# A change to a kernel

A Trainium2 kernel in raw Bass. Each change is traced through the code before it is run; then its result is given, and at the end why.

## The inputs

From the reference program:

~~~python
kernel_name = 'mk_macaron_d2_jaxref_r8_4db2c9'
~~~

The reference program's inputs, by name, type and shape:

~~~text
L0_attn_hidden_states: float32 [2, 1024, 512]
L0_attn_qkv_w: float32 [12288, 512]
L0_attn_out_w: float32 [512, 4096]
L0_attn_gate_w: float32 [4096, 512]
L0_attn_norm_w: float32 [4096]
L0_ffn_W_base: float32 [512, 512]
L0_ffn_b_base: float32 [512]
L0_ffn_W_gate: float32 [8, 512]
L0_ffn_A: float32 [8, 16, 512]
L0_ffn_B: float32 [8, 512, 16]
L1_attn_wq: float32 [512, 512]
L1_attn_bq: float32 [512]
L1_attn_wk: float32 [512, 128]
L1_attn_bk: float32 [128]
L1_attn_wv: float32 [512, 128]
L1_attn_bv: float32 [128]
L1_ffn_Wq: float32 [64, 512]
L1_ffn_Wr: float32 [48, 64]
L1_ffn_aux_keys: float32 [128, 64]
L1_ffn_aux_values: float32 [128, 512]
L1_ffn_Wvd: float32 [32, 512]
L1_ffn_Wvu: float32 [512, 32]
L1_ffn_Wu1: float32 [128, 512]
L1_ffn_bu1: float32 [128]
L1_ffn_Wu2: float32 [1, 128]
L1_ffn_bu2: float32 [1]
L1_ffn_gate_w1: float32 []
L1_ffn_gate_bias: float32 []
L1_ffn_log_rel: float32 [128]
~~~

## The kernel

This version passes the check below. Parts that the changes do not touch are left out, as marked.

~~~python
from contextlib import ExitStack
import numpy as np
import concourse.bass as bass
from concourse import mybir
# ... lines 5 to 10 stand in the diff
P = 128
D = 512
KC = D // P
NT = 16
T = NT * P
B = 2
# ... lines 17 to 22 stand in the diff
GT = T // G
CH = GT // P
BOT, RDIM, NSLOT, VB = 64, 48, 128, 32
H, KV, HD = 32, 8, 16
REP = H // KV
QK = H + KV
NSPLIT = 6
KS = NSPLIT * HD
HALF = P // 2
VW = 32
SENTINEL, TAKEN, TAKEN_LINE = -3.0e38, -3.3e38, -3.2e38
LOW = -1.0e30
GELU_SCALE = float(np.sqrt(2.0 / np.pi))
def fixed_below(value, n):
    return type(value) is int and value < n
class Chain:
    def __init__(self, eng, sem):
        self.eng, self.sem, self.n, self.base = eng, sem, 0, 0
    def beside(self, ins):
        self.n += 1
        ins.then_inc(self.sem, 1)
    def __call__(self, ins):
        self.n += 1
        ins.then_inc(self.sem, 1)
        self.eng.wait_ge(self.sem, self.base + self.n)
def apart(eng, sem):
    eng.sem_inc(sem, 1)
def looped(chains, eng, start, stop, steps, body):
    (chain,) = chains if chains else (None,)
    with eng.Fori(start, stop) as i:
# ... lines 53 to 61 left out
def program(nc, a, out):
    ctx = ExitStack()
    with ctx:
        def sb(name, shape, dt=F32, where=ctx):
            return where.enter_context(nc.sbuf_tensor(name, shape, dt))
        sems = {}
        def sem(name):
            if name not in sems:
                sems[name] = ctx.enter_context(nc.semaphore(name))
            return sems[name]
        psum = ctx.enter_context(nc.psum_tensor("psum", [P, 8, 512], F32))
        bank = [psum[:, i, :] for i in range(8)]
# ... lines 74 to 76 left out
        ones = sb("ones", [P, P])
# ... lines 78 to 88 left out
        x_dram = nc.dram_tensor("x_kept", [NT, P, D], F32, kind="Internal").ap()
# ... lines 90 to 142 left out
        rope = sb("rope", [P, TB, 2, HD], where=actx)
        qkb = sb("qkb", [P, 2, QK, HD], where=actx)
        rot = sb("rot", [P, 2, QK, HD], where=actx)
        rg = sb("rg", [P, 2, 2, 384], where=actx)
        pr = sb("pr", [P, 2, 2, NSLOT], where=actx)
        prt = sb("prt", [P, 2, 2, NSLOT], where=actx)
        gc = sb("gc", [P, 2, 2, P], where=actx)
        gt = sb("gt", [P, 2, 2, P], where=actx)
        gg = sb("gg", [P, 2, P], where=actx)
        actx.close()
        rec = sb("rec", [P, 4, 2, 2], where=tctx)
        qs = sb("qs", [P, 2, TB, 2, KS], BF16, where=tctx)
        ks = sb("ks", [P, TB, KS], BF16, where=tctx)
        qst = sb("qst", [P, 4, 2, TB * P], BF16, where=tctx)
        kst = sb("kst", [P, 2, TB * P], BF16, where=tctx)
        qup = sb("qup", [P, 2, 2, TB * P], BF16, where=tctx)
        kup = sb("kup", [P, 2, TB * P // 2], BF16, where=tctx)
        vst = sb("vst", [P, 2, TB, VW], where=tctx)
        pp = sb("pp", [P, 8, 512], where=tctx)
        m1 = sb("m1", [P, 2, TB], where=tctx)
        nm = sb("nm", [P, 2, 2 * TB], BF16, where=tctx)
        nmt = sb("nmt", [4 * TB, P], BF16, where=tctx)
        pvs = xb[:, 1, :]
        qr = xb[:, 0, 0:2 * TB * HD].rearrange("p (t j d) -> p t j d", t=TB, j=2)
        kr = xn[:, 0, 0:TB * HD].rearrange("p (t d) -> p t d", t=TB)
        osb = sb("osb", [P, 512], where=tctx)
        oo = sb("oo", [P, 2, 4, 2, HD], where=tctx)
        tctx.close()
        lctx = ExitStack()
        l_xn = sb("l_xn", [P, 2, D], where=lctx)
# ... lines 173 to 184 stand in the diff
        dt_tab = sb("dt_tab", [P, 2, P], where=lctx)
        kdec = sb("kdec", [P, LH], where=lctx)
        bdec = sb("bdec", [P, LH], where=lctx)
        nwh = sb("nwh", [P, LH], where=lctx)
        qT = sb("qT", [P, 2, GT], where=lctx)
        kvt = sb("kvt", [P, 2, CH, 2, P], where=lctx)
        kT = sb("kT", [P, GT], where=lctx)
        gate = sb("gate", [P, GT], where=lctx)
        qd = sb("qd", [P, GT], where=lctx)
        ktok = sb("ktok", [P, GT], where=lctx)
        sc = sb("sc", [P, GT], where=lctx)
        kvs = sb("kvs", [P, CH, P], where=lctx)
        at = sb("at", [P, GT], where=lctx)
        at2 = sb("at2", [P, GT], where=lctx)
        y1 = sb("y1", [P, GT], where=lctx)
        y_hi = sb("y_hi", [P, GT], F32R, where=lctx)
        y_lo = sb("y_lo", [P, GT], F32R, where=lctx)
        rnorm = sb("rnorm", [P, NT], where=lctx)
        lctx.close()
        PHASES = ["ffn_a", "lin", "ffn_b", "mem_a", "att", "mem_b"]
        phase_done = {p: sem(f"{p}_done") for p in PHASES}
        x_loaded, consts_loaded = sem("x_loaded"), sem("consts_loaded")
        pe_steps, act_steps = sem("pe_steps"), sem("act_steps")
        dve_steps, pool_steps = sem("dve_steps"), sem("pool_steps")
        RAISED = {}
        for what in ("bn", "xn", "xt", "xhi", "xlo"):
            RAISED[what] = {p: NT for p in PHASES}
        for what in ("ve", "sd", "norm"):
            RAISED[what] = {p: 1 for p in PHASES}
        RAISED["used"] = {"ffn_a": NT // 2, "ffn_b": NT // 2, "mem_a": NT // 2, "att": NT, "mem_b": NT // 2}
# ... lines 215 to 228 left out
        def enter(eng, phase):
            if before(phase) is not None:
# ... lines 231 to 242 left out
        def stats_dve(dve, chain, phase):
# ... lines 244 to 246 left out
            chain(dve.tensor_tensor(d[:, :], stats[:, :, 1], stats[:, :, 4], ALU.subtract))
# ... lines 248 to 252 left out
            chain(dve.reciprocal(rstd[:, :], rstd[:, :]))
# ... lines 254 to 262 left out
        def norm_dve(dve, phase, t, s, first, buf=None):
            buf = xn if buf is None else buf
            if not first:
                dve.wait_ge(sem("xt"), past(phase, "xt") + t - 1)
            dve.tensor_scalar(buf[:, s, :], x[:, t, :], rstd[:, bass.ds(t, 1)], nmr[:, bass.ds(t, 1)],
                              ALU.mult, ALU.add).then_inc(sem("xn"), 1)
        def norm_act(act, t, s):
            act.activation(xn[:, s, :], x[:, t, :], ACT.Identity, scale=rstd[:, bass.ds(t, 1)],
                           bias=nmr[:, bass.ds(t, 1)]).then_inc(sem("xn"), 1)
# ... lines 272 to 275 left out
        def transpose_pe(pe, phase, t, s, first, ps, buf=None):
            buf = xn if buf is None else buf
# ... lines 278 to 283 left out
        def hi_act(act, phase, t, s, used, ps, xh=None):
            xh = xt_hi if xh is None else xh
            act.wait_ge(sem("xt"), past(phase, "xt") + t + 1)
            if used is not None:
                act.wait_ge(sem("used"), past(phase, "used") + used)
            act.activation(xh[:, s, :, :], ps[:, :].rearrange("p (k n) -> p k n", k=KC), ACT.Copy)\
               .then_inc(sem("xhi"), 1)
        def lo_dve(dve, phase, t, s, ps, xh=None, xl=None):
            xh, xl = (xt_hi, xt_lo) if xh is None else (xh, xl)
            dve.wait_ge(sem("xhi"), past(phase, "xhi") + t + 1)
            dve.tensor_tensor(xl[:, s, :, :], ps[:, :].rearrange("p (k n) -> p k n", k=KC),
                              xh[:, s, :, :].bitcast(F32), ALU.subtract).then_inc(sem("xlo"), 1)
        def product_pe(pe, ps, s, hi, lo, c0, c1_, xh=None, xl=None, stop=True):
            xh, xl = (xt_hi, xt_lo) if xh is None else (xh, xl)
# ... lines 298 to 304 left out
        def exists(n, limit):
            return type(n) is not int or 0 <= n < limit
# ... lines 307 to 373 left out
        def ffn_act(act, phase):
            def pair(q, r):
# ... lines 376 to 379 left out
                if exists(q, NP):
# ... lines 381 to 385 left out
                    act.activation(hwt[:, :, :], FFN_H[:, 0:2 * P].rearrange("p (s n) -> p s n", s=2), ACT.Copy)\
# ... lines 387 to 395 left out
        def ffn_dve(dve, chain, phase):
            def route(q, r):
# ... lines 398 to 400 left out
                apart(dve, sem("apart_dve"))
                chain.beside(dve.max(top[:, 0, :], lg[:, 0, 0:8]))
                chain(dve.max(top[:, 1, :], lg[:, 1, 0:8]))
                dve.tensor_tensor(lgm[:, :, :], lg[:, :, 0:8], top[:, :, 0:1].to_broadcast([P, 2, 8]), ALU.subtract)\
                   .then_inc(sem("lg"), 1)
                chain(dve.tensor_copy(rep[:, :, 0:2], top[:, :, 0:2]))
                apart(dve, sem("apart_dve"))
# ... lines 408 to 413 left out
                chain(dve.tensor_reduce(rsum[:, 0, :], rw[:, :, :], AX, ALU.add))
                chain(dve.reciprocal(rsum[:, 1, :], rsum[:, 0, :]))
# ... lines 416 to 439 left out
                    los_dve(dve, phase, q + 1, 1 - r)
                if exists(q, NP):
                    route(q, r)
                if exists(q - 1, NP):
                    next_stats(q - 1)
            pairs(dve, chain, 2 * 11, pair)
            dve.wait_ge(sem("x"), past(phase, "x") + NT)
            dve.sem_inc(phase_done[phase], 1)
        QQ, KK, VV, GG = range(4)
        PJ = bank[0]
        PKV = [bank[1], bank[2]]
        TS, KVP, ATP = bank[3], bank[4], bank[5]
        OUTP = [bank[6], bank[7]]
        SLOTS = LH * G
        KINDS = ["q", "k", "v", "g", "o"]
        FIRST_TILES = [0, 1, 2, 3]
        TILES_IN = {(0, QQ): [4], (0, KK): [5], (0, VV): [6, 7],
                    (1, QQ): [8, 9], (1, KK): [10, 11, 12], (1, VV): [13, 14, 15]}
        def tiles_in(k, kind):
            return TILES_IN.get((k, kind), []) if type(k) is int else []
        def c_(c):
            return slice(c * P, (c + 1) * P)
        def heads(eng, chain, steps, slot):
            def head(h, first):
                for g in range(G):
                    slot(4 * h + g, h, g, h if g >= 1 else h - 1, h if g >= 2 else h - 1,
                         not first or g >= 1, not first or g >= 2, True)
            head(0, True)
            looped([chain] if chain else [], eng, 1, LH, steps, lambda h: head(h, False))
# ... lines 469 to 478 stand in the diff
                for w, xs in ((w_hi, xa_hi), (w_hi, xa_lo), (w_lo, xa_hi)):
                    for k in range(KC):
                        last = pe.matmul(PJ[:, :], w[:, kind, k, :], xs[:, k, g * GT:(g + 1) * GT],
                                         start=(n == 0), stop=(n == 3 * KC - 1))
                        n += 1
                last.then_inc(sem(f"proj_{KINDS[kind]}"), 1)
            def project_kv(half, h, g, between=None):
                if half == 0:
                    pe.wait_ge(sem("w_lo_k"), h + 1)
                    pe.wait_ge(sem("w_lo_v"), h + 1)
                for c in (0, 1):
                    t0 = g * GT + (2 * half + c) * P
                    n = 0
                    for xs, w in ((xa_hi, w_hi), (xa_lo, w_hi), (xa_hi, w_lo)):
                        for k in range(KC):
                            last = pe.matmul(PKV[half][:, c * 256:(c + 1) * 256].rearrange("p (a n) -> p a n", a=2),
                                             xs[:, k, t0:t0 + P], w[:, KK:VV + 1, k, :],
                                             start=(n == 0), stop=(n == 3 * KC - 1))
                            n += 1
                            if between and n % 6 == 2:
                                between(2 * c + n // 6)
                last.then_inc(sem("proj_kv"), 1)
            def turned(k, kind):
                later = tiles_in(k, kind)
                return (lambda n: turn(later[n]) if n < len(later) else None) if later else None
            def slot(k, h, g, h1, h2, has1, has2, has0):
                r, r1 = g % 2, (g + 1) % 2
                m, g1 = k - 1, (g - 1) % G
                if has0:
                    if has2:
                        pe.wait_ge(sem("act_g"), k - 1)
                    if fixed_below(h, 1):
                        pe.wait_ge(sem("xlo"), past("lin", "xlo") + CH * (g + 1))
                    project(QQ, h, g)
                    for t in tiles_in(k, QQ):
                        turn(t)
                if has1:
                    pe.wait_ge(sem("act_kv"), 2 * (m + 1))
                    if has2:
                        pe.wait_ge(sem("masked"), m)
                    for c in range(CH):
                        mm = pe.transpose(TS[:, c_(c)], kvt[:, r1, c, 0, :], ident[:, :])
                    mm.then_inc(sem("tr_k"), 1)
                if has0:
                    project_kv(0, h, g, turned(k, KK))
                if has1:
# ... lines 525 to 530 stand in the diff
                    pe.wait_ge(sem("kT_ready"), m + 1)
                    pe.wait_ge(sem("act_q"), m + 1)
                    for c in range(CH):
                        mm = pe.matmul(TS[:, c_(c)], kT[:, c_(c)], qT[:, r1, c_(c)], start=True, stop=True)
                    mm.then_inc(sem("score_ps"), 1)
                if has2:
                    pe.wait_ge(sem("w_lo_o"), h2 + 1)
                    pe.wait_ge(sem("y_lo_ready"), k - 1)
                def output(c):
                    u = 4 * (k - 2) + c
                    if fixed_below(u, 2):
                        pe.wait_ge(sem("xlo"), past("lin", "xlo") + NT)
                    if not fixed_below(u, 2):
                        pe.wait_ge(sem("acc_done"), u - 1)
                    for n, (l, w) in enumerate(((y_hi, ow_hi), (y_hi, ow_lo), (y_lo, ow_hi))):
                        mm = pe.matmul(OUTP[c % 2][:, :], l[:, c_(c)], w[:, :], start=(n == 0), stop=(n == 2))
                    mm.then_inc(sem("out_ps"), 1)
                if has0:
                    project_kv(1, h, g, output if has2 else turned(k, VV))
                elif has2:
                    for c in range(CH):
                        output(c)
                if has1:
                    if has0:
                        pe.wait_ge(sem("act_q"), k + 1)
                    else:
                        pe.wait_ge(sem("act_g"), k - 1)
                    project(GG, h1, g1)
                    pe.wait_ge(sem("masked"), m + 1)
                    pe.wait_ge(sem("qd_ready"), m + 1)
                    pe.wait_ge(sem("kv_ready"), m + 1)
                    if has2:
                        pe.wait_ge(sem("at_ready"), m)
                    for c in range(CH):
                        state = (c - 1) % CH if c or g1 % 2 else None
                        pe.matmul(ATP[:, c_(c)], kvt[:, r1, c, 1, :], sc[:, c_(c)], start=True, stop=state is None)
                        if state is not None:
                            mm = pe.matmul(ATP[:, c_(c)], kvs[:, state, :], qd[:, c_(c)], start=False, stop=True)
                    mm.then_inc(sem("at_ps"), 1)
            heads(pe, None, 0, slot)
            pe.wait_ge(sem("sq_done"), SLOTS)
            pe.wait_ge(sem("act_g"), SLOTS)
            for t in range(NT):
                mm = pe.matmul(bank[0][:, 2 * t:2 * t + 2], sq[:, t * P:(t + 1) * P], ones[:, 0:2],
                               start=True, stop=True)
            mm.then_inc(sem("ss_ps"), 1)
        def lin_act(act):
            stats_act(act, "lin")
# ... lines 579 to 585 stand in the diff
                if h is not None:
                    over, times = {4: ("out_ps", 4 * G), KK: ("proj_kv", 2 * G), VV: ("proj_kv", 2 * G)}.get(
                        kind, (f"proj_{KINDS[kind]}", G))
                    act.wait_ge(sem(over), times * (h + 1))
                if kind == 4:
# ... lines 591 to 597 stand in the diff
                whi(kind, 0, None)
            def slot(k, h, g, h1, h2, has1, has2, has0):
                r, r1 = g % 2, (g + 1) % 2
                m = k - 1
                more = has0 and not (type(h) is int and h == LH)
                if has0:
                    for t in tiles_in(k, QQ):
                        hi(t)
                    act.wait_ge(sem("proj_q"), k + 1)
# ... lines 607 to 613 stand in the diff
                    act.wait_ge(sem("tr_k"), m + 1)
                    if has2:
                        act.wait_ge(sem("score_ps"), m)
                    act.activation(kT[:, :], TS[:, :], ACT.Copy).then_inc(sem("kT_ready"), 1)
                if has0:
                    for half, kind in ((0, KK), (1, VV)):
                        for t in tiles_in(k, kind):
# ... lines 621 to 627 stand in the diff
                        whi(VV, h + 1, h)
                if has1:
# ... lines 630 to 636 stand in the diff
                    if has2:
                        act.wait_ge(sem("sq_done"), m)
                    act.activation(at[:, :], ATP[:, :], ACT.Copy).then_inc(sem("at_ready"), 1)
                    if has2:
                        act.wait_ge(sem("out_ps"), 4 * m)
                        if g == 1 and has0:
                            whi(4, h, h - 1)
                    act.wait_ge(sem("y1_ready"), m + 1)
                    act.activation(y_hi[:, :], y1[:, :], ACT.Copy, scale=nwh[:, bass.ds(h1, 1)])\
                       .then_inc(sem("y_hi_ready"), 1)
            heads(act, None, 0, slot)
            act.wait_ge(sem("ss_ve"), 1)
# ... lines 649 to 664 stand in the diff
            def slot(k, h, g, h1, h2, has1, has2, has0):
                r1 = (g + 1) % 2
                m, g1 = k - 1, (g - 1) % G
                for t in tiles_in(k, QQ) + tiles_in(k, KK):
                    normalise(t)
                if has1:
                    dve.wait_ge(sem("act_kv"), 2 * (m + 1))
                    if has2:
                        dve.wait_ge(sem("kv_ps"), m)
                        dve.wait_ge(sem("at_ps"), m)
                    dve.tensor_scalar(ktok[:, :].rearrange("p (c n) -> p c n", c=CH), kvt[:, r1, :, 0, :],
                                      kdec[:, bass.ds(h1, 1)], None, ALU.mult).then_inc(sem("ktok_ready"), 1)
                    dve.wait_ge(sem("tab_loaded"), 16 * (h1 + 1))
                    dve.wait_ge(sem("act_q"), m + 1)
                    dve.tensor_tensor(qd[:, :].rearrange("p (c n) -> p c n", c=CH),
                                      qT[:, r1, :].rearrange("p (c n) -> p c n", c=CH),
                                      dt_tab[:, 1, :].unsqueeze(1).to_broadcast([P, CH, P]), ALU.mult)\
                       .then_inc(sem("qd_ready"), 1)
                    dve.wait_ge(sem("kv_ps"), m + 1)
                    for c in range(CH - g1 % 2):
                        if g1 % 2 == 0 and c == 0:
                            chain(dve.tensor_copy(kvs[:, 0, :], KVP[:, c_(0)]))
                        else:
# ... lines 688 to 699 stand in the diff
                    if fixed_below(k, 3):
                        dve.wait_ge(sem("acc_zero"), 1)
                    for c in range(CH):
                        u = 4 * (k - 2) + c
                        tt = ((g - 2) % G) * CH + c
                        dve.wait_ge(sem("out_ps"), u + 1)
                        dve.tensor_tensor(x[:, tt, :], OUTP[c % 2][:, :], x[:, tt, :], ALU.add)\
                           .then_inc(sem("acc_done"), 1)
                if has1:
                    dve.wait_ge(sem("act_g"), m + 1)
                    dve.wait_ge(sem("at_ready"), m + 1)
                    if has2:
                        dve.wait_ge(sem("y_hi_ready"), m)
                    dve.scalar_tensor_tensor(y1[:, :], gate[:, :], 1.0, at[:, :], ALU.add, ALU.mult)\
                       .then_inc(sem("y1_ready"), 1)
                    dve.wait_ge(sem("y_hi_ready"), m + 1)
# ... lines 716 to 722 stand in the diff
                              1.0 / (LH * P), EPS, ALU.mult, ALU.add).then_inc(sem("ss_ve"), 1)
            dve.wait_ge(sem("ss_sd"), 1)
            chain(dve.reciprocal(rnorm[:, :], rnorm[:, :]))
            for n in range(XL):
                dve.wait_ge(sem(f"x_back{n}"), 16)
            with dve.Fori(0, G) as g:
                for c in range(CH):
                    t = CH * g + c
                    dve.scalar_tensor_tensor(x[:, t, :], x[:, t, :], rnorm[:, bass.ds(t, 1)], x_in[:, t, :],
                                             ALU.mult, ALU.add).then_inc(sem("lin_x"), 1)
                for c in range(CH):
                    dve.wait_ge(sem("lin_x"), CH * g + (c + 1))
                    bn_dve(dve, "ffn_b", CH * g + c)
            dve.wait_ge(sem("lin_x"), NT)
            dve.sem_inc(phase_done["lin"], 1)
        def lin_pool(pool, chain):
            def wlo(kind, n):
                pool.wait_ge(sem(f"w_hi_{KINDS[kind]}"), n + 1)
                if kind == 4:
                    pool.tensor_tensor(ow_lo[:, :], ow_raw[:, :], ow_hi[:, :].bitcast(F32), ALU.subtract)\
# ... lines 743 to 750 stand in the diff
            def slot(k, h, g, h1, h2, has1, has2, has0):
                m, g1 = k - 1, (g - 1) % G
                if fixed_below(k, 3) and has2:
                    pool.wait_ge(sem("x_kept"), 16)
                    pool.wait_ge(sem("xn"), past("lin", "xn") + NT)
                    pool.memset(x[:, :, :], 0.0).then_inc(sem("acc_zero"), 1)
# ... lines 757 to 762 stand in the diff
                    if g == 1 and has0 and has2:
                        wlo(4, h)
                    pool.wait_ge(sem("at_ready"), m + 1)
                    chain(pool.tensor_tensor(at2[:, :], at[:, :], at[:, :], ALU.mult))
                    part = sq[:, g1 * GT:(g1 + 1) * GT]
                    chain(pool.tensor_tensor(part, part, at2[:, :], ALU.add))
                    pool.wait_ge(sem("y1_ready"), m + 1)
                    pool.sem_inc(sem("sq_done"), 1)
            heads(pool, chain, 8, slot)
        def lin_sync(sp):
            sp.dma_start(kdec[:, :], a["kdec"]).then_inc(sem("lin_consts"), 16)
            sp.dma_start(bdec[:, :], a["bdec"]).then_inc(sem("lin_consts"), 16)
            sp.dma_start(nwh[:, :], a["norm_w"]).then_inc(sem("lin_consts"), 16)
            sp.dma_start(w_raw[:, :, :, :], a["w_heads"][0]).then_inc(sem("w_loaded"), 16)
            sp.dma_start(ow_raw[:, :], a["ow_heads"][0]).then_inc(sem("ow_loaded"), 16)
            sp.dma_start(dt_tab[:, :, :], a["decay"][0]).then_inc(sem("tab_loaded"), 16)
            sp.dma_start(x_dram.rearrange("t p n -> p t n"), x[:, :, :]).then_inc(sem("x_kept"), 16)
            def head(n):
                sp.wait_ge(sem("w_lo_g"), n)
                sp.dma_start(w_raw[:, :, :, :], a["w_heads"][n]).then_inc(sem("w_loaded"), 16)
                sp.wait_ge(sem("w_lo_o"), n)
                sp.dma_start(ow_raw[:, :], a["ow_heads"][n]).then_inc(sem("ow_loaded"), 16)
                sp.wait_ge(sem("masked"), 4 * n)
                sp.wait_ge(sem("qd_ready"), 4 * n)
                sp.dma_start(dt_tab[:, :, :], a["decay"][n])\
                  .then_inc(sem("tab_loaded"), 16)
            with sp.Fori(1, LH) as n:
                head(n)
            sp.wait_ge(sem("w_lo_g"), LH)
            sp.dma_start(w_raw[:, :, :, :], a["w_heads"][0]).then_inc(sem("w_loaded"), 16)
# ... lines 793 to 825 left out
        def mem_prep_act(act):
            act.wait_ge(sem("mp_rk"), 1)
            act.activation(small[0:RDIM, P:2 * P], bank[0][0:RDIM, 0:NSLOT], ACT.Copy).then_inc(sem("mp_rk_sb"), 1)
            act.wait_ge(sem("mp_v2"), 1)
            act.activation(v2t[0:VB, :], bank[1][0:VB, 0:NSLOT], ACT.Copy).then_inc(sem("mp_v2_sb"), 1)
            act.wait_ge(sem("mp_m"), 1)
            act.activation(small2[0:BOT, 0:P], bank[2][0:BOT, 0:NSLOT], ACT.Copy).then_inc(sem("mp_m_sb"), 1)
            act.wait_ge(sem("mp_v3"), 1)
            act.activation(v3[:, :], bank[3][:, :], ACT.Copy).then_inc(sem("mp_v3_sb"), 1)
            for k in range(KC):
                act.wait_ge(sem("mp_w"), k + 1)
                act.activation(kc(W1F)[:, k, 0:P], bank[4 + k][:, 0:P], ACT.Copy, scale=float(1 / np.sqrt(RDIM)))\
                   .then_inc(act_steps, 1)
                act.activation(kc(W1F)[:, k, P:2 * P], bank[4 + k][:, P:2 * P], ACT.Copy, scale=float(1 / np.sqrt(BOT)))\
                   .then_inc(act_steps, 1)
            act.wait_ge(act_steps, 2 * KC)
            for n, (raw, hi, _) in enumerate(MEM_SPLITS):
                act.activation(hi, raw, ACT.Copy).then_inc(sem("mem_hi"), 1)
        def split_att_act(act):
            act.wait_ge(sem("att_loaded"), ATT_LOADED)
            for raw, hi, _ in ATT_SPLITS:
                act.activation(hi, raw, ACT.Copy).then_inc(sem("att_hi"), 1)
        def split_lo_pool(pool, splits, name):
            for n, (raw, hi, lo) in enumerate(splits):
                pool.wait_ge(sem(f"{name}_hi"), n + 1)
                pool.tensor_tensor(lo, raw, hi.bitcast(F32), ALU.subtract).then_inc(sem(f"{name}_lo"), 1)
        MEM_A = [psum[:, 2:4, :], psum[:, 4:6, :]]
        MEM_Y = [bank[6], bank[7]]
        def mem_pe(pe, phase):
            pe.wait_ge(sem("ls"), past(phase, "ls") + 1)
            pe.matmul(MEM_Y[0][:, 0:2], ones[:, :], lsum[:, 0:2], start=True, stop=True).then_inc(sem("lm"), 1)
# ... lines 857 to 884 left out
        def mem_act(act, phase):
            act.wait_ge(sem("vh"), past(phase, "vh") + 1)
            act.activation(lv[:, :], lv[:, :], ACT.Ln, bias=1.0, accum_out=lsum[:, 0:1]).then_inc(sem("lv"), 1)
            def pair(q, r):
                if exists(q - 1, NP):
# ... lines 890 to 892 left out
                    act.activation(prt[:, 1 - r, :, :], MEM_A[1 - r][:, :, 384:512], ACT.Copy).then_inc(sem("prt"), 1)
# ... lines 894 to 898 left out
                if exists(q - 1, NP):
                    act.wait_ge(sem("learned"), past(phase, "learned") + q)
                    act.activation(th1[:, 1 - r, :], lrn[:, 1 - r, :], ACT.Tanh, scale=0.5).then_inc(sem("t1"), 1)
                    for s in (0, 1):
# ... lines 903 to 905 left out
                        act.activation(xb[:, s, :], x[:, t, :], ACT.Identity, scale=hr[:, bass.ds(t, 1)],
                                       bias=hn[:, bass.ds(t, 1)]).then_inc(sem("xb"), 1)
                    act.wait_ge(sem("u"), past(phase, "u") + q)
                    act.activation(th2[:, 1 - r, :], uu[:, 1 - r, :], ACT.Tanh, scale=0.5).then_inc(sem("t2"), 1)
                if exists(q, NP):
                    act.wait_ge(sem("cubic"), past(phase, "cubic") + q + 1)
                    act.activation(gt[:, r, :, :], gc[:, r, :, :], ACT.Tanh, scale=GELU_SCALE).then_inc(sem("gt"), 1)
# ... lines 913 to 921 left out
        def mem_pool(pool, chain, phase):
            def cubic(q, r):
# ... lines 924 to 928 left out
                apart(pool, sem("apart_pool"))
# ... lines 930 to 940 left out
            def gate_in(q, r):
                pool.wait_ge(sem("t1"), past(phase, "t1") + q + 1)
                apart(pool, sem("apart_pool"))
                chain(pool.tensor_scalar(gu_in[:, :], th1[:, r, :], 1.25, 1.25, ALU.mult, ALU.add))
                chain(pool.tensor_tensor(gu_in[:, :], gu_in[:, :], nv[:, bass.ds(2 * q, 2)], ALU.add))
                for s1, s2, op0, op1 in ((0.0, 5.0, ALU.max, ALU.min), (-0.5, 1.0 / 1.5, ALU.add, ALU.mult),
                                         (0.0, 1.0, ALU.max, ALU.min)):
                    apart(pool, sem("apart_pool"))
                    chain(pool.tensor_scalar(gu_in[:, :], gu_in[:, :], s1, s2, op0, op1))
                apart(pool, sem("apart_pool"))
# ... lines 951 to 960 left out
        def mem_dve(dve, chain, phase):
# ... lines 962 to 967 left out
            dve.sem_inc(sem("ls"), 1)
            dve.wait_ge(sem("lm"), past(phase, "lm") + 1)
            chain(dve.tensor_scalar(mean1[:, 0:1], MEM_Y[0][:, 0:1], 1.0 / T, 1e-6, ALU.mult, ALU.add))
            chain(dve.reciprocal(mean1[:, 1:2], mean1[:, 0:1]))
            dve.tensor_scalar(nv[:, :], lv[:, :], mean1[:, 1:2], 0.5, ALU.mult, ALU.mult).then_inc(sem("nv"), 1)
            dve.wait_ge(sem("nv"), past(phase, "nv") + 1)
            def learned(q, r):
                dve.wait_ge(sem("gelu"), past(phase, "gelu") + q + 1)
                chain(dve.tensor_reduce(gm[:, 0, :], gg[:, :, :], AX, ALU.add))
                dve.tensor_scalar(lrn[:, r, :], gm[:, 0, :], sc3[:, 0:1], None, ALU.add).then_inc(sem("learned"), 1)
            def route(q, r):
# ... lines 979 to 985 left out
                apart(dve, sem("apart_dve"))
                for s, done in ((0, chain.beside), (1, chain)):
                    done(dve.max(mtop[:, s, :], rg[:, r, s, 0:P]))
                apart(dve, sem("apart_dve"))
# ... lines 990 to 995 left out
                dve.tensor_reduce(nmx[:, r, :], am, AX, ALU.max, negate=True).then_inc(sem("am"), 1)
            def add(q, r):
# ... lines 998 to 1000 left out
                chain(dve.reciprocal(gm[:, 3, :], psm[:, r, :]))
# ... lines 1002 to 1024 left out
            dve.sem_inc(phase_done[phase], 1)
# ... lines 1026 to 1050 left out
        def qkv_pool(pool):
            def tile(t, s, first, last, pos):
# ... lines 1053 to 1056 left out
                for half in (0, 1):
                    lo_, hi_ = half * (HD // 2), (1 - half) * (HD // 2)
# ... lines 1059 to 1070 left out
        def qkv_dve(dve, chain):
# ... lines 1072 to 1112 left out
            dve.sem_inc(sem("att_qkv"), 1)
# ... lines 1114 to 1135 left out
        def att_pe(pe):
# ... lines 1137 to 1173 left out
            def maxima(kv, d):
# ... lines 1175 to 1182 left out
                apart(pe, sem("apart_pe"))
# ... lines 1184 to 1214 left out
            def step(kv, st):
                if (e := at_step(st, -15, 16)) is not None:
# ... lines 1217 to 1221 left out
                for i in range(4):
                    if i == 2:
                        for j, offset in ((0, -14), (1, -10)):
                            if (dq := at_step(st, offset, TB)) is not None:
# ... lines 1226 to 1236 left out
                if (d := at_step(st, 11, TB)) is not None:
                    turn_out(kv, d)
                if (d := at_step(st, -3, TB)) is not None:
                    maxima(kv, d)
            walk(None, pe, 0, step)
        def att_act(act):
            act.wait_ge(sem("att_qkv"), 1)
            def keys(kv, e):
# ... lines 1245 to 1250 left out
                act.activation(kst[0:KS, e % 2, :], TRB[0:KS, :], ACT.Copy).then_inc(sem("stack_sb"), 1)
            def queries(kv, d, j):
# ... lines 1253 to 1258 left out
                act.activation(qst[0:KS, d % 4, j, :], TRB[0:KS, :], ACT.Copy).then_inc(sem("stack_sb"), 1)
            def step(kv, st):
                g, e = SPAN * kv + st, at_step(st, -15, 16)
                if exists(g, SPAN * KV):
                    for i in range(4):
# ... lines 1264 to 1266 left out
                        act.activation(pp[:, 4 * (st % 2) + i, :], ST[i % 2][:, :], ACT.Exp, scale=0.25)\
                           .then_inc(sem("probs"), 1)
                        if i == 0 and e is not None:
                            keys(kv, e)
                elif e is not None:
                    keys(kv, e)
                for j, offset in ((0, -14), (1, -10)):
                    if (d := at_step(st, offset, TB)) is not None:
                        queries(kv, d, j)
                d = at_step(st, 8, TB)
                if d is not None and exists(4 * kv + d, UNITS):
# ... lines 1278 to 1280 left out
                    act.activation(pvs[:, :], PV[:, :], ACT.Copy).then_inc(sem("pv_sb"), 1)
                d = at_step(st, 11, TB)
                if d is not None and exists(4 * kv + d, UNITS):
# ... lines 1284 to 1287 left out
                    act.activation(osb[:, :], TR[:, :], ACT.Copy).then_inc(sem("out_read"), 1)
                d = at_step(st, -3, TB)
                if d is not None and exists(4 * kv + d, UNITS):
# ... lines 1291 to 1294 left out
                    act.activation(nmt[:, :], TRB[0:2 * PAIR * TB, 0:P], ACT.Copy).then_inc(sem("nmt_ready"), 1)
            walk(None, act, 0, step)
        def att_dve(dve, chain):
            def step(kv, st):
                d, pos = (st + 12) // TB, (st + 12) % TB
                u = 4 * kv + d
                if exists(u, UNITS):
                    if pos == 0 and not fixed_below(u, 1):
                        dve.wait_ge(sem("nm_ready"), u)
                    for i in range(2 * pos, 2 * pos + 2):
                        dve.wait_ge(sem("score2"), 16 * u + (i + 1))
                        dve.tensor_reduce(m1[:, i // TB, i % TB:i % TB + 1], SB[i % 2].rearrange("p h n -> p (h n)"),
                                          AX, ALU.max).then_inc(sem("max_read"), 1)
                if pos == TB - 1 and exists(u, UNITS):
# ... lines 1309 to 1313 left out
                    dve.scalar_tensor_tensor(nm[:, 1, :], flat_m, -1.0, nm[:, 0, :], ALU.mult, ALU.subtract)\
                       .then_inc(sem("nm_ready"), 1)
                d = at_step(st, 12, TB)
                if d is not None and exists(4 * kv + d, UNITS):
# ... lines 1318 to 1321 left out
                    dve.reciprocal(rec[:, :, :, :].rearrange("p i j h -> p i (j h)"),
# ... lines 1323 to 1332 left out
            dve.sem_inc(phase_done["att"], 1)
        def att_pool(pool, chain):
            pool.wait_ge(sem("att_qkv"), 1)
            def stack(src, res, row, order):
                (h0, *hs), (m0, *ms), (l0,) = order
                apart(pool, sem("apart_pool"))
                chain(pool.tensor_copy(row(h0), src))
                chain(pool.tensor_tensor(res, src, row(h0), ALU.subtract))
                apart(pool, sem("apart_pool"))
                chain(pool.tensor_copy(row(m0), res))
                chain(pool.tensor_tensor(row(l0), res, row(m0), ALU.subtract))
                for i, first in [(i, h0) for i in hs] + [(i, m0) for i in ms]:
                    apart(pool, sem("apart_pool"))
                    chain(pool.tensor_copy(row(i), row(first)))
            def add(kv, d):
# ... lines 1348 to 1356 left out
                view = x[:, b * TB:(b + 1) * TB, bass.ds((kv + d // 4) * (REP * HD) + d % 2 * (PAIR * HD), PAIR * HD)]
                pool.tensor_tensor(view, view, oo[:, :, :, :, :].rearrange("p h i j d -> p (h i) (j d)"), ALU.add)\
                    .then_inc(sem("out_added"), 1)
            def queries(kv, e, pair):
# ... lines 1361 to 1363 left out
                stack(qk[:, t0:t0 + TB, bass.ds(kv * REP + PAIR * pair, PAIR), :], qr,
                      lambda i: qs[:, pair, :, :, i * HD:(i + 1) * HD], ((0, 2, 5), (1, 3), (4,)))
                pool.sem_inc(sem("q_stacked"), 1)
            def slot(kv, e):
# ... lines 1368 to 1370 left out
                stack(qk[:, t0:t0 + TB, bass.ds(H + kv, 1), :].rearrange("p t h d -> p t (h d)"), kr,
                      lambda i: ks[:, :, i * HD:(i + 1) * HD], ((0, 1, 4), (2, 3), (5,)))
                pool.sem_inc(sem("k_stacked"), 1)
# ... lines 1374 to 1378 left out
                apart(pool, sem("apart_pool"))
                chain(pool.tensor_copy(vst[:, e, :, 0:HD], vv[:, t0:t0 + TB, bass.ds(kv, 1), :]
                                       .rearrange("p t h d -> p t (h d)")))
                pool.sem_inc(sem("v_ready"), 1)
                add(kv, 2 * e - 3)
            def head(kv):
                slot(kv, 0)
                slot(kv, 1)
# ... lines 1387 to 1390 left out
        def att_sync(sp):
            def keys_up(kv, e):
                n = 2 * kv + e
                sp.wait_ge(sem("stack_sb"), TURNS * n + 1)
                if not fixed_below(n, 2):
                    apart(sp, sem("apart_sp"))
                    sp.wait_ge(sem("score2"), 32 * (n - 1))
                apart(sp, sem("apart_sp"))
                sp.dma_start(kup[HALF:P, e, :], kst[0:HALF, e, 512:1024]).then_inc(sem("k_up"), 16)
            def queries_up(kv, d, j):
                u = 4 * kv + d
                sp.wait_ge(sem("stack_sb"), stacks_done(kv, d, j))
                if not fixed_below(u, 2):
                    apart(sp, sem("apart_sp"))
                    sp.wait_ge(sem("score2"), 16 * (u - 1))
                apart(sp, sem("apart_sp"))
                sp.dma_start(qup[HALF:P, d % 2, j, :], qst[0:HALF, d, j, :]).then_inc(sem("q_up"), 16)
            def maxima(kv, d):
# ... lines 1409 to 1412 left out
                apart(sp, sem("apart_sp"))
# ... lines 1414 to 1449 left out
        def _(act):
# ... lines 1451 to 1454 left out
            for raw, hi, _ in FFN_SPLITS:
                act.activation(hi, raw, ACT.Copy).then_inc(sem("ffn_hi"), 1)
            act.wait_ge(consts_loaded, 16)
            act.activation(identb[:, :], ident[:, :], ACT.Copy).then_inc(sem("identb_ready"), 1)
# ... lines 1459 to 1500 left out
        def _(dve):
            chain = Chain(dve, dve_steps)
            chain(dve.memset(ones[:, :], 1.0))
# ... lines 1504 to 1510 left out
            dve.sem_inc(sem("hb_ready"), 1)
# ... lines 1512 to 1547 left out
def decay_tables():
    f = np.float32
    slope = ((1.0 / 2.0 ** (8.0 / LH)) ** (np.arange(LH) + 1.0) * (1.0 - 1 / (32 - 1 + 1e-05) + 1e-05)).astype(f)
# ... lines 1551 to 1556 left out
    both = np.stack([diag, np.broadcast_to(q[:, None, :], diag.shape)], axis=2)
    block = np.broadcast_to(np.exp(-slope * P).T, (P, LH))
    return both.astype(f), np.ascontiguousarray(k.T).astype(f), np.ascontiguousarray(block).astype(f)
# ... lines 1560 to 1564 left out
    both = np.stack([np.concatenate([c, c], 1), np.concatenate([-s, s], 1)], axis=1)
# ... lines 1566 to 1570 left out
def kernel(**inputs):
# ... lines 1572 to 1577 left out
    arr["x"] = i["L0_attn_hidden_states"].reshape(T, D)
    arr["ident"] = np.eye(P, dtype=f)
    arr["b_base"] = rows(i["L0_ffn_b_base"])
    arr["w_base_t"] = chunked(i["L0_ffn_W_base"].T)
    a_t = i["L0_ffn_A"].reshape(E * R, D).T
    arr["w_ag_t"] = chunked(np.concatenate([a_t, i["L0_ffn_W_gate"].T, np.zeros((D, 256 - P - E), f)], axis=1))
    arr["lora_b_t"] = i["L0_ffn_B"].transpose(0, 2, 1).reshape(E * R, D)
    qkv = i["L0_attn_qkv_w"].reshape(LH, 3, P, KC, P)
    gw = i["L0_attn_gate_w"].reshape(LH, 1, P, KC, P)
    arr["w_heads"] = np.concatenate([qkv, gw], axis=1).transpose(0, 4, 1, 3, 2)
    arr["ow_heads"] = i["L0_attn_out_w"].T.reshape(LH, P, D)
    arr["norm_w"] = i["L0_attn_norm_w"].reshape(LH, P).T
# ... lines 1590 to 1595 left out
    arr["wr_t"] = i["L1_ffn_Wr"].T
    arr["keys_t"] = i["L1_ffn_aux_keys"].T
    arr["values_t"] = chunked(i["L1_ffn_aux_values"].T).reshape(P, KC * NSLOT)
    arr["wvd_t"] = chunked(i["L1_ffn_Wvd"].T).reshape(P, KC * VB)
    arr["wvu_t"] = i["L1_ffn_Wvu"].T
    arr["wu1_t"] = chunked(i["L1_ffn_Wu1"].T)
# ... lines 1602 to 1607 left out
    aps = {n: nc.dram_tensor(f"in_{n}", v.shape, F32, kind="ExternalInput").ap() for n, v in arr.items()}
    out = nc.dram_tensor("out_x", (T, D), F32, kind="ExternalOutput").ap()
    program(nc, aps, out)
    r = _run(nc, [{f"in_{n}": v for n, v in arr.items()}], core_ids=[0])
    return np.asarray(r.results[0]["out_x"]).reshape(B, T // B, D)
~~~

## The check

Each version is built for the chip and then run in the instruction-level simulator with its race detector on. The run must end, and the outputs must be finite and agree with the reference within bounds. A version can fail by a data race, a semaphore race, a deadlock, NaN or inf, wrong values, a read of memory that it has not written, or a refusal by the build. The simulator fills memory that was never written with NaN and refuses most reads of bytes that still belong to an earlier tile.

## Change 1, to the kernel above

~~~diff
--- before.py
+++ after.py
@@ -5,6 +5,7 @@
 F32 = mybir.dt.float32
 F32R = mybir.dt.float32r
 BF16 = mybir.dt.bfloat16
+F16 = mybir.dt.float16
 ALU = mybir.AluOpType
 ACT = mybir.ActivationFunctionType
 AX = mybir.AxisListType.X
@@ -17,6 +18,7 @@
 XL = 4
 TB = NT // B
 EPS = 1e-5
+X_UP, W_TOP, W_LEAST = 1024.0, 2.0 ** 15, 1e-30
 E, R = 8, 16
 LH = 32
 G = 4
@@ -173,12 +175,17 @@
         back = ExitStack()
         x_in = sb("x_in", [P, NT, D], where=back)
         back.close()
-        xa_hi = sb("xa_hi", [P, KC, T], F32R, where=lctx)
-        xa_lo = sb("xa_lo", [P, KC, T], F32R, where=lctx)
+        xa_hi = sb("xa_hi", [P, KC, T], F16, where=lctx)
+        xa_lo = sb("xa_lo", [P, KC, T], F16, where=lctx)
         sq = sb("sq", [P, T], where=lctx)
         w_raw = sb("w_raw", [P, 4, KC, P], where=lctx)
-        w_hi = sb("w_hi", [P, 4, KC, P], F32R, where=lctx)
-        w_lo = sb("w_lo", [P, 4, KC, P], F32R, where=lctx)
+        w_hi = sb("w_hi", [P, 4, KC, P], F16, where=lctx)
+        w_lo = sb("w_lo", [P, 4, KC, P], F16, where=lctx)
+        w_max = sb("w_max", [P, 2], where=lctx)
+        w_sum = sb("w_sum", [P, 2], where=lctx)
+        w_up = sb("w_up", [P, 1], where=lctx)
+        w_down = sb("w_down", [P, LH + 1], where=lctx)
+        w_half = sb("w_half", [P, LH + 1], where=lctx)
         ow_raw = sb("ow_raw", [P, D], where=lctx)
         ow_hi = sb("ow_hi", [P, D], F32R, where=lctx)
         ow_lo = sb("ow_lo", [P, D], F32R, where=lctx)
@@ -469,10 +476,15 @@
             slot(SLOTS, LH, 0, LH - 1, LH - 1, True, True, False)
             slot(SLOTS + 1, LH, 1, LH, LH - 1, False, True, False)
         def lin_pe(pe):
+            def bound(n):
+                pe.wait_ge(sem("w_max"), n + 1)
+                pe.matmul(KVP[:, 3 * P:3 * P + 2], ones[:, :], w_max[:, :], start=True, stop=True)\
+                  .then_inc(sem("w_bound"), 1)
             def turn(t):
                 transpose_pe(pe, "lin", t, t % 2, t < 2, OUTP[t % 2], l_xn)
             for t in FIRST_TILES:
                 turn(t)
+            bound(0)
             def project(kind, h, g):
                 pe.wait_ge(sem(f"w_lo_{KINDS[kind]}"), h + 1)
                 n = 0
@@ -525,6 +537,8 @@
                     pe.wait_ge(sem("ktok_ready"), m + 1)
                     if has2:
                         pe.wait_ge(sem("kv_ready"), m)
+                    if has0 and g == 2:
+                        bound(h + 1)
                     for c in range(CH - g1 % 2):
                         mm = pe.matmul(KVP[:, c_(c)], ktok[:, c_(c)], kvt[:, r1, c, 1, :], start=True, stop=True)
                     mm.then_inc(sem("kv_ps"), 1)
@@ -579,7 +593,8 @@
             def hi(t):
                 act.wait_ge(sem("xt"), past("lin", "xt") + t + 1)
                 act.activation(xa_hi[:, :, t * P:(t + 1) * P],
-                               OUTP[t % 2].rearrange("p (k n) -> p k n", k=KC), ACT.Copy).then_inc(sem("xhi"), 1)
+                               OUTP[t % 2].rearrange("p (k n) -> p k n", k=KC), ACT.Copy, scale=X_UP)\
+                   .then_inc(sem("xhi"), 1)
             for t in FIRST_TILES:
                 hi(t)
             def whi(kind, n, h):
@@ -591,7 +606,7 @@
                     act.wait_ge(sem("ow_loaded"), 16 * (n + 1))
                     act.activation(ow_hi[:, :], ow_raw[:, :], ACT.Copy).then_inc(sem("w_hi_o"), 1)
                 else:
-                    act.wait_ge(sem("w_loaded"), 16 * (n + 1))
+                    act.wait_ge(sem("w_scaled"), 4 * n + (kind + 1))
                     act.activation(w_hi[:, kind, :, :], w_raw[:, kind, :, :], ACT.Copy)\
                        .then_inc(sem(f"w_hi_{KINDS[kind]}"), 1)
             for kind in range(5):
@@ -607,7 +622,9 @@
                     if has2:
                         act.wait_ge(sem("at_ps"), k - 1)
                         act.wait_ge(sem("qd_ready"), k - 1)
-                    act.activation(qT[:, r, :], PJ[:, :], ACT.Silu).then_inc(sem("act_q"), 1)
+                    if g == 0 and not (type(h) is int and h == LH):
+                        act.wait_ge(sem("w_unscale"), h + 1)
+                    act.activation(qT[:, r, :], PJ[:, :], ACT.Silu, scale=w_down[:, bass.ds(h, 1)]).then_inc(sem("act_q"), 1)
                     if g == 3:
                         whi(QQ, h + 1, h)
                 if has1:
@@ -621,7 +638,8 @@
                             hi(t)
                         act.wait_ge(sem("proj_kv"), 2 * k + (half + 1))
                         act.activation(kvt[:, r, 2 * half:2 * half + 2, :, :],
-                                       PKV[half].rearrange("p (c a n) -> p c a n", c=2, a=2), ACT.Silu)\
+                                       PKV[half].rearrange("p (c a n) -> p c a n", c=2, a=2), ACT.Silu,
+                                       scale=w_down[:, bass.ds(h, 1)])\
                            .then_inc(sem("act_kv"), 1)
                     if g == 3:
                         whi(KK, h + 1, h)
@@ -630,7 +648,8 @@
                     act.wait_ge(sem("proj_g"), m + 1)
                     if has2:
                         act.wait_ge(sem("y1_ready"), m)
-                    act.activation(gate[:, :], PJ[:, :], ACT.Tanh, scale=0.5).then_inc(sem("act_g"), 1)
+                    act.activation(gate[:, :], PJ[:, :], ACT.Tanh, scale=w_half[:, bass.ds(h1, 1)])\
+                       .then_inc(sem("act_g"), 1)
                     if g == 0 and has0:
                         whi(GG, h, h - 1)
                     act.wait_ge(sem("at_ps"), m + 1)
@@ -649,16 +668,35 @@
             act.activation(rnorm[:, :], rnorm[:, :], ACT.Sqrt).then_inc(sem("ss_sd"), 1)
         def lin_dve(dve, chain):
             stats_dve(dve, chain, "lin")
+            def biggest(n):
+                dve.wait_ge(sem("w_loaded"), 16 * (n + 1))
+                dve.tensor_reduce(w_max[:, :], w_raw[:, :, :, :].rearrange("p (a j) k n -> p a (j k n)", a=2), AX,
+                                  ALU.max, apply_absolute_value=True).then_inc(sem("w_max"), 1)
+            def scale(n):
+                dve.wait_ge(sem("w_bound"), n + 1)
+                chain(dve.tensor_copy(w_sum[:, :], KVP[:, 3 * P:3 * P + 2]))
+                apart(dve, sem("apart_dve"))
+                chain(dve.tensor_tensor(w_sum[:, 0:1], w_sum[:, 0:1], w_sum[:, 1:2], ALU.add))
+                chain(dve.tensor_scalar(w_sum[:, 0:1], w_sum[:, 0:1], 1.0 / W_TOP, W_LEAST, ALU.mult, ALU.max))
+                dve.reciprocal(w_up[:, 0:1], w_sum[:, 0:1]).then_inc(sem("w_scale"), 1)
+                chain(dve.tensor_scalar(w_down[:, bass.ds(n, 1)], w_sum[:, 0:1], 1.0 / X_UP, None, ALU.mult))
+                chain(dve.tensor_scalar(w_half[:, bass.ds(n, 1)], w_sum[:, 0:1], 0.5 / X_UP, None, ALU.mult))
+                dve.sem_inc(sem("w_unscale"), 1)
             def normalise(t):
                 dve.wait_ge(sem("xhi"), past("lin", "xhi") + t + 1)
-                dve.tensor_tensor(xa_lo[:, :, t * P:(t + 1) * P], OUTP[t % 2].rearrange("p (k n) -> p k n", k=KC),
-                                  xa_hi[:, :, t * P:(t + 1) * P].bitcast(F32), ALU.subtract)\
+                dve.scalar_tensor_tensor(xa_lo[:, :, t * P:(t + 1) * P],
+                                         OUTP[t % 2].rearrange("p (k n) -> p k n", k=KC), X_UP,
+                                         xa_hi[:, :, t * P:(t + 1) * P], ALU.mult, ALU.subtract)\
                    .then_inc(sem("xlo"), 1)
                 if t + 2 < NT:
                     norm_dve(dve, "lin", t + 2, t % 2, False, l_xn)
             for t in (0, 1):
                 norm_dve(dve, "lin", t, t, True, l_xn)
-            for t in FIRST_TILES:
+            biggest(0)
+            for t in FIRST_TILES[:2]:
+                normalise(t)
+            scale(0)
+            for t in FIRST_TILES[2:]:
                 normalise(t)
             dve.wait_ge(sem("lin_consts"), 48)
             chain(dve.tensor_scalar(nwh[:, :], nwh[:, :], 0.5, None, ALU.mult))
@@ -688,12 +726,16 @@
                             chain(dve.scalar_tensor_tensor(kvs[:, c, :], kvs[:, (c - 1) % CH, :],
                                                            bdec[:, bass.ds(h1, 1)], KVP[:, c_(c)],
                                                            ALU.mult, ALU.add))
+                    if has0 and g == 2:
+                        scale(h + 1)
                     dve.sem_inc(sem("kv_ready"), 1)
                     dve.wait_ge(sem("score_ps"), m + 1)
                     dve.tensor_tensor(sc[:, :].rearrange("p (c n) -> p c n", c=CH),
                                       TS[:, :].rearrange("p (c n) -> p c n", c=CH),
                                       dt_tab[:, 0, :].unsqueeze(1).to_broadcast([P, CH, P]), ALU.mult)\
                        .then_inc(sem("masked"), 1)
+                    if has0 and g == 1:
+                        biggest(h + 1)
                 for t in tiles_in(k, VV):
                     normalise(t)
                 if has2:
@@ -716,7 +758,7 @@
                     dve.scalar_tensor_tensor(y_lo[:, :], y1[:, :], nwh[:, bass.ds(h1, 1)],
                                              y_hi[:, :].bitcast(F32), ALU.mult, ALU.subtract)\
                        .then_inc(sem("y_lo_ready"), 1)
-            heads(dve, chain, 14, slot)
+            heads(dve, chain, 14 + 5, slot)
             dve.wait_ge(sem("acc_done"), 4 * SLOTS)
             dve.wait_ge(sem("ss_ps"), 1)
             dve.tensor_scalar(rnorm[:, :], bank[0][:, 0:2 * NT].rearrange("p (t c) -> p t c", c=2)[:, :, 0],
@@ -743,8 +785,15 @@
                         .then_inc(sem("w_lo_o"), 1)
                 else:
                     pool.tensor_tensor(w_lo[:, kind, :, :], w_raw[:, kind, :, :],
-                                       w_hi[:, kind, :, :].bitcast(F32), ALU.subtract)\
+                                       w_hi[:, kind, :, :], ALU.subtract)\
                         .then_inc(sem(f"w_lo_{KINDS[kind]}"), 1)
+            def scaled(n):
+                pool.wait_ge(sem("w_scale"), n + 1)
+                for kind in range(4):
+                    apart(pool, sem("apart_pool"))
+                    pool.tensor_scalar(w_raw[:, kind, :, :], w_raw[:, kind, :, :], w_up[:, 0:1], None,
+                                       ALU.mult).then_inc(sem("w_scaled"), 1)
+            scaled(0)
             for kind in range(5):
                 wlo(kind, 0)
             chain(pool.memset(sq[:, :], 0.0))
@@ -757,6 +806,8 @@
                 if has0 and g == 3:
                     for kind in (QQ, KK, VV):
                         wlo(kind, h + 1)
+                if has0 and g == 2:
+                    scaled(h + 1)
                 if has1:
                     if g == 0 and has0:
                         wlo(GG, h)
~~~

### Trace

1. Hunks in order.
- `F16`; constants `X_UP, W_TOP, W_LEAST`.
- `xa_hi/xa_lo`, `w_hi/w_lo` become F16; new `w_max, w_sum [P,2]`, `w_up [P,1]`, `w_down, w_half [P,33]`.
- PE: `bound(n)`, a matmul into `KVP[:, 384:386]` (bank 4), semaphores `w_max`, `w_bound`; called at the start and at g == 2.
- ACT: `hi` scales by 1024; `whi` waits `w_scaled` instead of `w_loaded`; Silu and Tanh take scales from `w_down`/`w_half`; wait on `w_unscale`.
- DVE: `biggest`, `scale`; `normalise` becomes `scalar_tensor_tensor`; start order; chain steps 14 + 5.
- Pool: `w_lo` without bitcast; `scaled(n)` multiplies `w_raw` in place, four `w_scaled` increments.

2. Space. `x_in` is 16·512·4 = 32768 bytes per partition and was laid over `xa_hi` (4·2048·4 = 32768). Now `xa_hi` and `xa_lo` are 16384 each, so `x_in` covers both and ends exactly where `sq` begins. Can the reload of `x_in` hit `xa_lo` while it is still read? The reload's waits are left out. In `project` the passes run `(w_hi, xa_hi), (w_hi, xa_lo), (w_lo, xa_hi)` and only the last matmul increments; the last pass reads `xa_hi`. A wait that protected `xa_hi` must therefore be behind the last product, and so behind every `xa_lo` read, matmuls completing in program order. `sq` is untouched. The total shrinks by about 40 KiB, so later `lctx` buffers move down; what lies under them from other phases is not printed.

3. Start-up. Does the new order deadlock? DVE: norm 0, 1; `biggest(0)` waits `w_loaded` 16, which SP raises with no printed wait. Then `normalise(0)`, `normalise(1)` also issue norms 2 and 3. PE turns 0..3 need those four norms, and turns 2 and 3 reuse banks 6 and 7 after tiles 0 and 1 have been split; all precede `scale(0)`. Only then does DVE wait `w_bound` 1, which PE raises after turn 3. ACT's `hi(0..3)` needs only `xt`. No cycle: had `scale(0)` preceded `normalise(1)`, turn 3 would have starved.
Pool waits `w_scale` 1 and scales four kinds; ACT's `whi(0..3)` waits `w_scaled` 1..4; `wlo` follows.

4. Next weights, head h. `biggest(h+1)` in DVE slot 4h+1 waits `w_loaded` 16(h+2). SP issues that load after `w_lo_g` ≥ h+1 and, from the turn before, `masked`, `qd_ready` ≥ 4h. The latter come from DVE slot 4h. `w_lo_g` h+1 is Pool's `wlo(GG, h)` in slot 4h, waiting for ACT's `whi(GG, h, h-1)`, which needs `proj_g` 4h from PE slot 4h. Does PE slot 4h need DVE slot 4h+1? Its `output(3)` waits `acc_done` ≥ 4(4h-2)+2, raised in DVE slot 4h; `y_lo_ready` 4h-1 comes from slot 4h-1; `masked`, `qd_ready`, `kv_ready` 4h from slot 4h. None does, so it is a stall at most.
For h = 0 the load waits `w_lo_g` 1 from the opening `wlo` loop. For h = 31 `biggest(32)` needs 528: one opening load, 31 in the loop and the closing `w_heads[0]` give 33·16 = 528. `w_down` has column 32.

5. Slot 4h+2. PE: `ktok_ready` m+1, `kv_ready` m, then `bound(h+1)` waits `w_max` h+2, raised in DVE slot 4h+1. DVE in slot 4h+2 raises `ktok_ready`, waits `kv_ps` m+1, runs the three `kvs` steps, then `scale(h+1)` waits `w_bound` h+2, already before `kv_ps` in PE order. Pool waits `w_scale` h+2 ahead of its `at_ready` work; ACT's `at` in that slot needs `sq_done` m = 4h+1, from Pool's slot 4h+1. PE's outputs need `w_lo_o` h+1 from Pool slot 4h+1. ACT at g == 3 waits `w_scaled` 4(h+1)+1, from Pool slot 4h+2. All run forward.

6. Bank 4. At g == 2, g1 = 1, so the KV matmuls write c = 0..2, columns 0..383; 384..385 are left alone. Their `start=True` clears the written bits of the bank, but the Trainium skill's PSUM page says only bits are cleared and unwritten bytes keep their data, and nothing accumulates onto the bound. Does DVE's copy collide with PE writing the bank? The copy comes after `kv_ps` m+1, from the last KV matmul; PE's next write to bank 4 is behind `kv_ready` m+1, raised by `sem_inc` after `scale`. The previous slot's read of column 384 (c = 3) is over before `kv_ready` m, which `bound` follows. In the opening, the first KV matmul waits `ktok_ready` 1, after the chained copy. Bank 4 is ordered.

7. Small buffers. `w_max` is rewritten by `biggest(h+1)` after DVE saw `w_bound` h+1. `w_up` is rewritten after the next load, which followed `w_lo_g`, which followed `w_hi_g`, which waited all four `w_scaled`; Pool's reads are over. `w_sum` is chained before each reader; the unchained `reciprocal` only reads it. `w_down` column h is complete before `w_unscale` h+1, on which ACT waits at g == 0; `w_half` column h1 is covered by the same increment.

8. `w_raw` in place. Pool writes after `w_scale`, behind `w_loaded` and behind DVE's `tensor_reduce` through `w_max`, `w_bound`. ACT reads after `w_scaled`; Pool's `wlo` after `w_hi`. The next DMA is behind `w_lo_g`, the last reader of that head. Head 32 never has GG read by `whi` or `wlo`; harmless.

9. Chain steps. `CH - g1 % 2` over g1 = 3, 0, 1, 2 is 3+4+3+4 = 14. `scale` calls `chain` five times, once per head: 19, as written; `reciprocal` uses its own semaphore. Head 0 and `scale(0)` lie outside the loop.

10. Legality. The matmuls pair F16 with F16 and F32 with F32. `scalar_tensor_tensor` takes one PSUM input. Pool touches SBUF only, its scalar `w_up` is `[P,1]`. The reduce view merges contiguous dims to [P, 2, 1024] and writes [P, 2]. Whether the builder accepts `apply_absolute_value` is not shown; `negate` stands on the same call in printed code. ACT scales with `[P,1]` pointers elsewhere, and the ScalarE page allows them.

11. Values. The bound is the sum of 256 maxima, at least the largest weight, so scaled weights stay at or below 2^15. Normalised x is at most √512 ≈ 22.6, times 1024 about 23170, below 65504. The scaled maximum is at least 2^15/256 = 128, so the low halves keep about 22 bits together. `w_down` = bound/2^15/1024 undoes both factors; `w_half` adds the 0.5 for Tanh. Every product read by ACT (q, k and v, gate) is rescaled; the output weights keep F32R and no scale.

12. Weighing. No fault follows from the printed lines. The riskiest new access is DVE's read of `KVP[:, 384:386]` beside the KV matmuls; `dve.wait_ge(sem("kv_ps"), m + 1)` and the `kv_ready` increment after `scale` close it. What remains open is the unseen reload, the moved addresses and whether the builder accepts `apply_absolute_value`. The forecast is a pass.

Verdict before the run: it passes the check (chance of passing: 84 in 100).

### Result

The version passed the check. It also gave the right result on a Trainium2 chip.

## Why change 1 passed

A near version failed with a data race:

~~~text
PsumBankConflict: PSUM bank conflict (core 0): DVE READ(psum) and the earlier PE WRITE(psum) both use PSUM bank 4, partitions 0-31, and nothing orders them: the earlier instruction is PE instruction #740 and engine DVE is only synchronized with PE instructions through #739.
Prior Instruction I-13393 :  PE Matmult wait:S[w_max]>=2 out=[dt.float32@psum_set+2432:[[4096, 128], [1, 2]]] in=[dt.float32@w_max_set:[[2, 128], [1, 2]], dt.float32@ones_set:[[128, 128], [1, 128]]] start_tensor_calc=True stop_tensor_calc=True tile_size=(128, 128) tile_position=(0, 0)  update:S[w_bound]++1
[cut]
~~~

From that version to this one (the hunks that bear on the fault; 5 others are left out):

~~~diff
--- before.py
+++ after.py
@@ -538,9 +538,9 @@
                     if has2:
                         pe.wait_ge(sem("kv_ready"), m)
+                    if has0 and g == 2:
+                        bound(h + 1)
                     for c in range(CH - g1 % 2):
                         mm = pe.matmul(KVP[:, c_(c)], ktok[:, c_(c)], kvt[:, r1, c, 1, :], start=True, stop=True)
                     mm.then_inc(sem("kv_ps"), 1)
-                    if has0 and g == 2:
-                        bound(h + 1)
                     pe.wait_ge(sem("kT_ready"), m + 1)
                     pe.wait_ge(sem("act_q"), m + 1)
~~~

The place that could most easily break is PSUM bank 4. `bound(h + 1)` writes `KVP[:, 3 * P:3 * P + 2]`, while DVE reads the KV products from the same bank for `kvs`. Different columns give no protection: the Trainium skill's PSUM page says two engines must be kept apart by bank and quadrant, not by address.

Here `bound(h + 1)` is issued before the KV matmuls. Its end is therefore covered by `mm.then_inc(sem("kv_ps"), 1)` on the last of them, since matmuls complete in program order. DVE waits `kv_ps` at `m + 1` before reading the bank. `scale(h + 1)` copies the bound before `dve.sem_inc(sem("kv_ready"), 1)`, and the next slot's KV matmuls wait for that count.

The near version issued `bound(h + 1)` after the `kv_ps` increment. Its message names PE #740, writing `psum_set+2432`, which is 4·512 + 384, with `S[w_max]>=2`, so h = 0. DVE was synchronized only through #739, likely the last KV matmul, and the DVE read is likely a `kvs` step, issued before that version's `scale` waited for `w_bound`. Moving `bound` in front of the KV matmuls puts it under the same increment.

The trace in hindsight. The forecast was right. Steps 5 and 6 decided it: step 5 notes `w_bound` is "already before `kv_ps` in PE order", though step 6 tests only the copy and the previous slot's `kvs` read, and not the same slot's `kvs` reads against `bound`.

Step 5 is false for one head: "PE's outputs need `w_lo_o` h+1 from Pool slot 4h+1". At h = 0, has2 is false at g = 1, so that increment comes from the opening `wlo` loop; the conclusion stands.

Step 2 inferred the left-out reload wait of `x_in`. The pass settles in the simulator that wait, the moved addresses and step 10's doubt over `apply_absolute_value`; the chip run also gave the right result.

To carry over. When a matmul is added into spare columns of a PSUM bank that another engine already reads, check that it waits for that engine's previous read, that it is issued before the matmul whose increment releases that reader (or that a wait orders it and the read), and that the bank's next write waits for the new read.
